# A change to a kernel

A Trainium2 kernel in raw Bass. Each change is traced through the code before it is run; then its result is given, and at the end why.

## The kernel

This version passes the check below. Parts that the changes do not touch are left out, as marked.

~~~python
from contextlib import ExitStack
import numpy as np
import concourse.bass as bass
from concourse import mybir
F32 = mybir.dt.float32
I32 = mybir.dt.int32
U32 = mybir.dt.uint32
BF16 = mybir.dt.bfloat16
F32R = mybir.dt.float32r
ALU = mybir.AluOpType
ACT = mybir.ActivationFunctionType
AX = mybir.AxisListType.X
P = 128
NB = 16
# ... lines 15 to 21 stand in the diff
L0A = [("wq", 4096), ("wo", 4096), ("wk", 1024), ("wv", 512), ("bq", 32), ("bk", 8),
       ("bv", 512), ("bo", 1), ("sink", 64)]
L0F = [("gk", 16), ("gb", 16), ("w1", 1024), ("w3", 1024), ("w2", 2048), ("sw1", 128),
       ("sw3", 128), ("sw2", 128)]
L1F = [("phi", 2048), ("phib", 2048), ("phic", 16), ("ew", 8192)]
EB = [("eb", 2048)]
SM = [("wlat", 96), ("wq96", 512), ("wk96", 512), ("wv96", 128), ("wproj", 512), ("bproj", 1),
# ... lines 29 to 34 left out
L3F = [("wg", 8), ("w1", 2048), ("w3", 2048), ("w2", 2048)]
PACKS = {"const": CONST, "mods": MODS, "l0a": L0A, "l0f": L0F, "l1f": L1F, "eb": EB, "sm": SM,
         "l2f": L2F, "l3f": L3F}
def width(spec):
    return sum(w for _, w in spec)
class Chain:
    def __init__(self, sem):
        self.sem, self.n = sem, 0
    def then(self, inst):
        inst.then_inc(self.sem, 1)
        self.n += 1
        return self.n
    def hold(self, e):
        if self.n:
            e.wait_ge(self.sem, self.n)
class Sig:
    def __init__(self, sem, base):
        self.sem, self.base = sem, base
    def __call__(self, v):
        return self.sem, self.base + v
def past(e, sig, v):
    if v > 0:
        e.wait_ge(sig.sem, sig.base + v)
def done(inst, sig, when=True):
    if when:
        inst.then_inc(sig.sem, 1)
class Region:
    def __init__(self, ap, width_):
        self.ap, self.w, self.at = ap, width_, 0
    def get(self, n):
        a = self.at
        self.at += n
        assert self.at <= self.w, (self.at, self.w)
        return self.ap[:, a:a + n]
    def many(self, n, w):
        return [self.get(w) for _ in range(n)]
def views(tile, spec, at=0):
# ... lines 72 to 84 left out
        sem, base = k.counted[key]
# ... lines 86 to 88 left out
def setup(nc, ctx, dram, out):
# ... lines 90 to 92 left out
    sem = lambda n: ctx.enter_context(nc.semaphore(n))
    one = lambda n: Sig(sem(n), 0)
    k.cd, k.cp, k.ca, k.cq = (Chain(sem(f"s_{n}")) for n in ("dve", "pe", "act", "pool"))
# ... lines 96 to 100 left out
    sb = lambda n, w: ctx.enter_context(nc.sbuf_tensor(n, [P, w], F32))
    k.X = sb("X", 4096)
    k.HT = sb("HT", 4096)
    k.W1 = sb("W1", width(L1F))
    k.W2 = sb("W2", width(L2F))
    k.W3 = sb("W3", width(SM))
    k.C_tile = sb("C", width(CONST))
    k.C = views(k.C_tile, CONST)
# ... lines 109 to 115 stand in the diff
    k.s_aggr, k.s_h, k.s_turned, k.s_xn = one("s_aggr"), one("s_h"), one("s_turned"), one("s_xn")
    k.s_var, k.s_std = one("s_var"), one("s_std")
# ... lines 118 to 120 left out
    k.bank = [ctx.enter_context(nc.psum_tensor(f"ps{i}", [P, 512], F32)) for i in range(8)]
# ... lines 122 to 125 left out
def transpose(k, e, out, in_):
    return e.transpose(out, in_, k.C["ident"])
def stats(k, e, i):
    n = k.n_stats
    k.n_stats += 1
    st = k.st6[:, 6 * (n % 4):6 * (n % 4) + 6]
    past(e, k.s_aggr, n - 3)
    k.cd.then(e.bn_stats(st, k.X[:, i * 128:(i + 1) * 128]))
    k.cd.hold(e)
    e.bn_aggr(k.MV[:, 2 * i:2 * i + 2], st).then_inc(k.s_aggr.sem, 1)
# ... lines 136 to 139 left out
    r.at = width(MODS)
# ... lines 141 to 176 left out
    c.then(e.scalar_tensor_tensor(out=b, in0=g, scalar=-1.0, in1=g, op0=ALU.mult, op1=ALU.max))
# ... lines 178 to 183 left out
    g.l, g.no = l, no
    g.col = k.modT[:, 96 * l + 80:96 * l + 96]
    return g
def gate_rows_pe(k, g, e):
    for h in range(4):
        past(e, k.s_rows, 4 * g.no + h - 1)
        for j in range(4):
            b = 4 * h + j
            done(e.matmul(k.bank[7 - h % 2][:, 128 * j:128 * j + 128], g.col[:, b:b + 1].broadcast_to([P, 128]),
                          k.C["ident"], start=True, stop=True), k.s_row, j == 3)
def gate_rows_act(k, g, e):
# ... lines 195 to 206 stand in the diff
    return n
def layernorm_dve(k, n, e, *ends):
    e.wait_ge(*k.s_aggr(32 * (n.no + 1)))
# ... lines 210 to 216 stand in the diff
        if i > 7:
            e.wait_ge(*k.s_turned(32 * n.no + i - 7))
        e.tensor_scalar(n.xn[i % 8], k.X[:, i * 128:(i + 1) * 128], n.mean[:, i:i + 1], n.rstd[:, i:i + 1],
                        ALU.subtract, ALU.mult).then_inc(k.s_xn.sem, 1)
def layernorm_pe(k, n, e, logits=None):
    for i in range(NT):
        c, j = divmod(i, 4)
        e.wait_ge(*k.s_xn(32 * n.no + i + 1))
        if c > 3:
            e.wait_ge(*k.s_h(16 * n.no + 2 * (c - 3)))
        transpose(k, e, k.bank[c % 4][:, 128 * j:128 * j + 128], n.xn[i % 8]).then_inc(k.s_turned.sem, 1)
        if logits is not None and c > 1 and j % 2:
            logits(2 * (c - 2) + j // 2)
# ... lines 230 to 241 stand in the diff
    a = K()
    a.l, a.w, a.t_w, a.no = l, w, t_w, no
    a.nG, a.HG, a.d, a.CH = 8, 8, 64, 4
    a.scale = a.d ** -0.5
    a.groups, a.units = NB * a.nG, 2 * NB * a.nG
    R, G, W = Region(k.T, TW), Region(k.gbbc, 2048), Region(k.W3, width(SM))
# ... lines 248 to 257 left out
    a.yT = G.get(256)
    a.nsink = R.get(64)
    b_ = k.bank
    a.Sb, a.Tb, a.Ob, a.side, a.acc = b_[0:3], b_[3:5], b_[5], b_[6], b_[7]
    a.uses = {}
    for n in range(a.groups):
        for part in ("q0", "kv", "q1"):
# ... lines 265 to 272 left out
def attention_rounds(a):
    for i in range(a.units + 6):
        at = lambda lag: i - lag if 0 <= i - lag < a.units else None
        n, odd = divmod(i, 2)
        ahead = n + 1 if n + 1 < a.groups else None
# ... lines 278 to 351 left out
    for step in ("q0", "kv", "q1"):
        project(step, 0)
    for i, at, odd, ahead, n in attention_rounds(a):
# ... lines 355 to 378 left out
    s, w, c_ = a.s, a.w, k.cd
# ... lines 380 to 382 left out
    e.scalar_tensor_tensor(out=a.isold, in0=k.C["ident"], scalar=-NEG, in1=k.C["mwin"][:, 0:128], op0=ALU.mult,
                           op1=ALU.add).then_inc(s["part"].sem, 1)
    e.tensor_tensor(a.isnew, k.C["ident"], k.C["tri"], ALU.add).then_inc(s["part"].sem, 1)
# ... lines 386 to 406 left out
                            a.side[:, 256:512].rearrange("p (t w) -> p t w", t=2), bv, ALU.add).then_inc(s["free"].sem, 1)
# ... lines 408 to 416 left out
        sm, mx = a.Sm[i % 2], a.mxs[i % 4]
# ... lines 418 to 457 left out
    for step in ("kv", "q1"):
        project(step, 0)
    for i, at, odd, ahead, n in attention_rounds(a):
# ... lines 461 to 491 left out
                e.tensor_scalar(a.yT, a.acc[:, 0:256], w["bo"], ga, ALU.add, ALU.mult).then_inc(s["y"].sem, 1)
            if ahead is not None and ahead % 2 == 0:
                project("kv", ahead)
def attention_act(k, a, e):
# ... lines 496 to 498 left out
    def project(n):
# ... lines 500 to 502 left out
        for c in range(2):
            done(e.activation(a.qT[n % 2][:, 256 * c:256 * c + 256], a.side[:, 256 * c:256 * c + 256], ACT.Identity,
                              bias=w["bq"][:, 4 * g + c:4 * g + c + 1], scale=1.0), s["free"], c == 1)
    def weights(i, first, last):
        for x in range(first, last):
            c = 4 + x if x < 4 else x - 4
            at, w_ = 128 * x, 128
            done(e.activation(a.Pr[i % 4][:, at:at + w_], a.Sm[i % 2][:, at:at + w_], ACT.Exp,
                              bias=a.ngs[i % 4][:, c:c + 1], scale=a.scale,
                              accum_out=a.dens[i % 4][:, c:c + 1]), s["exps"], x == 7)
    def turned(i):
# ... lines 514 to 528 left out
    for i, at, odd, ahead, n in attention_rounds(a):
# ... lines 530 to 547 left out
def attention_pool(k, a, e):
    s = a.s
    e.wait_ge(*k.s_h(16 * a.no + 16))
    e.wait_ge(*a.t_w)
    for pt in a.PT:
        e.memset(pt[:, 0:1024], 0.0).then_inc(s["zero"].sem, 1)
    for i in range(a.units):
        e.wait_ge(*s["inv"](i + 1))
        for at, c in ((0, 4), (512, 0)):
            pr = a.Pr[i % 4][:, at:at + 512].rearrange("p (h t) -> p h t", h=4)
# ... lines 558 to 566 stand in the diff
    a.qT, a.kT = ([k.QK[:, 512 * i + 2560 * j:512 * i + 2560 * j + 512] for i in range(5)] for j in range(2))
    R, G = Region(k.T, TW), Region(k.gbbc, 2048)
    a.PT = R.many(2, 2048)
    a.oT, a.va = R.many(2, 1024), R.many(2, 1024)
    a.whole, a.mb, a.junk = R.many(2, 512), R.many(2, 256), [k.W2[:, 384 * i:384 * i + 384] for i in range(2)]
    a.mx, a.rin = R.many(2, 32), R.many(2, 16)
    a.pick, a.hb = R.get(256).bitcast(BF16), R.get(16).bitcast(BF16)
# ... lines 574 to 589 stand in the diff
    yield "wo", 0
    for s in range(-9, a.slots + 9):
        if 0 <= s < a.slots:
# ... lines 593 to 604 stand in the diff
            n = (s + ahead) // 4
            if 0 <= n < NB and (step != "lat" or a.causal):
                yield step, n
# ... lines 608 to 611 left out
def heads_room(a, e, step, n):
    u = a.uses[step, n]
    past(e, a.s["free1" if u % 2 else "free0"], u // 2)
    return a.side[u % 2]
def heads_filled(a, e, step, n):
    u = a.uses[step, n]
    e.wait_ge(*a.s["side"](u + 1))
    return a.side[u % 2], a.s["free1" if u % 2 else "free0"]
# ... lines 620 to 641 stand in the diff
                    r = slice(32 * g, 32 * g + 32)
                    if kt == 0:
# ... lines 644 to 650 left out
        elif step in ("near0", "near1"):
# ... lines 652 to 678 left out
        elif step in ("lat", "q0", "q1", "k0", "k1", "v"):
# ... lines 680 to 705 left out
        elif step in ("nat0", "nat1"):
# ... lines 707 to 726 left out
        elif step == "out":
            o = heads_room(a, e, step, n)
            e.wait_ge(*heads_taken(a, "wo", 0))
            e.wait_ge(*heads_taken(a, "back", n))
            e.matmul(o[:, 0:256], a.wo, a.oc[n % 2], start=True, stop=True).then_inc(s["side"].sem, 1)
        else:
            o = heads_room(a, e, step, n)
            e.wait_ge(*heads_taken(a, "out", n))
# ... lines 735 to 744 stand in the diff
    for x in a.rows[0] + a.rows[1]:
        c_.then(e.memset(x, 0.0))
    c_.hold(e)
    turned = k.C["ident"].rearrange("p (g c d) -> p c g d", g=2, c=2)
# ... lines 749 to 752 left out
    c_.then(e.tensor_scalar(a.bga, k.modT[:, 96 * a.l + 32:96 * a.l + 48], w["bo"], None, ALU.mult))
    c_.hold(e)
# ... lines 755 to 763 stand in the diff
                g = 2 * int(step[4]) + p
                e.wait_ge(*s["near"](4 * n + g + 1))
# ... lines 766 to 774 left out
        elif step in PARTS and not a.causal:
            j, m = int(step[1]), 4 * n + PARTS.index(step)
            past(e, s["low"], m - 1)
            o, free = heads_filled(a, e, step, n)
            bias = w[f"b{step[0]}3"][:, 2 * j:2 * j + 2].unsqueeze(2).broadcast_to([P, 2, 256])
            e.tensor_tensor(a.whole[m % 2].rearrange("p (c t) -> p c t", c=2), o[:, :].rearrange("p (c t) -> p c t", c=2),
                            bias, ALU.add).then_inc(free.sem, 1)
        elif step == "mb":
            mb = a.mb[n % 2].rearrange("p (x w) -> p x w", w=32)
# ... lines 784 to 791 left out
            e.tensor_tensor(mb[:, :, 1:8:2], m3, mb[:, :, 0:8:2], ALU.subtract).then_inc(s["mb"].sem, 1)
        elif step == "pv":
# ... lines 794 to 796 left out
            o, free = heads_filled(a, e, step, n)
            e.tensor_copy(a.oT[b % 2][:, 256 * c:256 * c + 256], o[:, 0:256]).then_inc(free.sem, 1)
        elif step == "v":
# ... lines 800 to 802 left out
            o, free = heads_filled(a, e, step, n)
# ... lines 804 to 810 left out
        elif step in ("nat0", "nat1"):
            qt = int(step[3])
            o3 = a.oN[n % 2][:, 128 * qt:128 * qt + 128].rearrange("p (h w) -> p h w", w=8)
            if n >= 2:
                e.wait_ge(*filled("back", n - 2))
            o, free = heads_filled(a, e, step, n)
# ... lines 817 to 821 left out
        elif step == "wo":
            o, free = heads_filled(a, e, step, n)
            e.tensor_copy(a.wo, o[:, 0:128]).then_inc(free.sem, 1)
        elif step == "x":
            x = k.X[:, n * 256:n * 256 + 256]
            o, free = heads_filled(a, e, step, n)
            e.tensor_tensor(x, x, o[:, 0:256], ALU.add).then_inc(free.sem, 1)
        elif step == "stats":
# ... lines 830 to 842 stand in the diff
                e.wait_ge(*s["far"](4 * n + g + 1))
                e.activation(a.PT[n % 2][:, 512 * g:512 * g + 256 + a.w1], a.far[g][:, 0:256 + a.w1], ACT.Exp, bias=0.0,
                             scale=a.scale).then_inc(s["exp"].sem, 1)
        elif step == "lat":
            if n >= 2:
                e.wait_ge(*filled("v", n - 2))
            o, free = heads_filled(a, e, step, n)
            e.activation(a.lats[n % 2][0:96, :], o[0:96, 0:256], ACT.Copy, bias=0.0, scale=1.0).then_inc(free.sem, 1)
        elif step in PARTS:
# ... lines 852 to 856 left out
            if a.causal:
                past(e, s["low"], m - 1)
                o, free = heads_filled(a, e, step, n)
# ... lines 860 to 865 left out
        elif step == "mt":
            past(e, s["far"], 16 * (n - 1))
            o, free = heads_filled(a, e, step, n)
            e.activation(a.mT[n % 2], o[:, 0:256], ACT.Copy, bias=0.0, scale=1.0).then_inc(free.sem, 1)
        elif step == "out":
# ... lines 871 to 874 left out
            o, free = heads_filled(a, e, step, n)
            e.activation(a.yT[n % 2], o[:, 0:256], ACT.Identity, bias=a.bga[:, n:n + 1],
                         scale=k.modT[:, 96 * a.l + 32 + n:96 * a.l + 33 + n]).then_inc(free.sem, 1)
        elif step == "back":
            if n >= 2:
# ... lines 880 to 895 stand in the diff
            if a.causal:
                e.wait_ge(*heads_taken(a, step, n))
            else:
                e.wait_ge(*s["high"](m + 1))
            e.tensor_tensor(dst, a.whole[m % 2], dst.bitcast(F32), ALU.subtract).then_inc(s["low"].sem, 1)
        elif step == "far" and a.causal:
            e.wait_ge(*s["exp"](4 * n + 4))
            p4 = a.PT[n % 2].rearrange("p (g t q) -> p g t q", g=4, q=128)[:, :, 0:4:2, :]
            e.affine_select(p4, p4, [[0, 4], [0, 2], [1, 128]], ALU.is_ge, 0.0, base=0,
                            channel_multiplier=-1).then_inc(s["kept"].sem, 1)
# ... lines 906 to 931 left out
    f.comb = v3(r.get(NT * 16), 16)
    n0 = r.at
    f.g = big.get(512), big.get(512), r.get(128), r.get(128), r.get(512), r.get(512), r.get(32), r.get(256).bitcast(BF16)
    f.C = big.get(4096).bitcast(BF16)
    f.one, f.row, f.later = [r.get(64).bitcast(BF16) for _ in range(2)], r.get(64).bitcast(BF16), r.get(256).bitcast(BF16)
    r.at = n0
# ... lines 938 to 941 left out
        e.tensor_scalar(one, k.C["ident"], by, None, ALU.mult).then_inc(f.s["ready"].sem, 1)
# ... lines 943 to 963 left out
    s, m, g, gr, x_, wt, den, C = f.g
# ... lines 965 to 1008 left out
    c.then(q.scalar_tensor_tensor(out=wt, in0=f.ranks[:, :], scalar=4.0, in1=m, op0=ALU.is_lt, op1=ALU.mult))
# ... lines 1010 to 1016 left out
    q.tensor_tensor(f.comb[:, :, 0:16], by_token(wt), bc(den, 16), ALU.mult).then_inc(f.s["comb"].sem, 1)
GATE_UNITS = {0: 3, 3: 4, 7: 5, 11: 6}
GATE_TAKEN = {0: 0, 3: 1, 7: 2, 11: 3, 15: 4}
FOLD_LAG = 10
def fold_plan(k, l, no, gate, t_w, r):
    f = K()
    f.l, f.no, f.gate, f.t_w = l, no, gate, t_w
    f.w = views(k.W2, L0F)
    big = Region(k.W1, width(L1F))
    gate_groups_plan(k, f, r, big)
    r.at = 1024
# ... lines 1028 to 1034 stand in the diff
               down=72, sum=8, scaled=64, ct=8, ctp=8, folded=1)
    f.d_co = [Sig(k.dsem[n], 16) for n in ("x", "l0f")]
# ... lines 1037 to 1044 left out
    for B in range(8):
# ... lines 1046 to 1058 left out
    B, x = divmod(u - FOLD_LAG, 9)
    return (B + 1,) if x == 2 and 1 <= B < 7 else ()
def fold_pe(k, f, e):
# ... lines 1062 to 1064 left out
    for u in range(72 + FOLD_LAG):
# ... lines 1066 to 1068 left out
        if u < 72:
            B, x_e = divmod(u, 9)
# ... lines 1071 to 1074 left out
            e.matmul(k.bank[2 * (u % 2)][:, :], w1, x, start=True, stop=True).then_inc(s["gated"].sem, 1)
            past(e, s["hidden"], u - 1)
            e.matmul(k.bank[2 * (u % 2) + 1][:, :], w3, x, start=True, stop=True).then_inc(s["lifted"].sem, 1)
        for g in fold_turns(u):
# ... lines 1079 to 1091 stand in the diff
                e.wait_ge(*s["folded"](1))
            e.wait_ge(*(s["scaled"](8 * B + x_e + 1) if x_e < 8 else s["hidden"](d + 1)))
            w2 = f.w2[:, x_e, 0] if x_e < 8 else w["sw2"]
# ... lines 1095 to 1114 stand in the diff
        e.wait_ge(*s["silu"](u + 1))
        e.wait_ge(*s["lifted"](u + 1))
        past(e, s["down"], u + 1 - len(f.h))
        e.tensor_tensor(f.h[u % len(f.h)], k.bank[2 * (u % 2) + 1][:, :], f.sg[u % 2], ALU.mult).then_inc(s["hidden"].sem, 1)
    def scale(u):
        B, x_e = divmod(u, 9)
# ... lines 1121 to 1126 left out
        e.tensor_tensor(hh, hh, f.cB[n % 3], ALU.mult).then_inc(s["scaled"].sem, 1)
# ... lines 1128 to 1133 left out
        e.tensor_tensor(rows(t), rows(f.acc[B % 2][:, :]), g, ALU.mult).then_inc(s["sum"].sem, 1)
# ... lines 1135 to 1144 left out
    for u in range(FOLD_LAG, 72 + FOLD_LAG + 1):
        if u - FOLD_LAG + 2 < 72:
# ... lines 1147 to 1168 stand in the diff
    f.s = sems(k, "f", logits=1, gexp=1, comb=1, ready=19, beats=15, ranked=1, gated=u, lifted=u, silu=u, hidden=u, half=8,
               down=u, sum=u + 8, scaled=24, tox=8, ct=8, ctp=8)
# ... lines 1171 to 1175 left out
    B, x = divmod(u - MOE_LAG, 16)
    return (B + 1,) if x == 4 and 0 <= B < 7 else ()
def moe_pe(k, f, e):
    s, w, l, E = f.s, f.w, f.l, f.E
    for sem, v in f.ends:
        e.wait_ge(sem, v)
    for u in range(8 * E + MOE_LAG):
# ... lines 1183 to 1185 left out
        if u < 8 * E:
            B, x_e = divmod(u, E)
# ... lines 1188 to 1190 left out
            e.matmul(k.bank[2 * (u % 2)][:, :], w1, x, start=True, stop=True).then_inc(s["gated"].sem, 1)
            past(e, s["hidden"], u - 1)
            e.matmul(k.bank[2 * (u % 2) + 1][:, :], w3, x, start=True, stop=True).then_inc(s["lifted"].sem, 1)
        for g in moe_turns(u):
            if g == 0:
# ... lines 1196 to 1201 stand in the diff
            d = u - MOE_LAG
# ... lines 1203 to 1208 stand in the diff
                for j in range(4):
                    i = 4 * B + j
                    done(e.matmul(f.yb[(v - 1) % 3][:, 128 * j:128 * j + 128], f.cT[0:16, 128 * i:128 * i + 128],
                                  w["b2"][0:16, :], start=True, stop=True), s["half"], j == 3)
            past(e, s["sum"], v - 2)
            e.wait_ge(*s["hidden"](d + 1))
# ... lines 1215 to 1236 stand in the diff
        e.wait_ge(sem, v)
    def hidden(u):
        x_e = u % E
        e.wait_ge(*s["silu"](u + 1))
        e.wait_ge(*s["lifted"](u + 1))
        past(e, s["down"], u + 1 - len(f.h))
        e.scalar_tensor_tensor(out=f.h[u % len(f.h)], in0=k.bank[2 * (u % 2) + 1][:, :], scalar=w["b3"][:, x_e:x_e + 1],
                               in1=f.sg[u % 3], op0=ALU.add, op1=ALU.mult).then_inc(s["hidden"].sem, 1)
# ... lines 1245 to 1247 left out
    e.wait_ge(*s["comb"](1))
    at = [None] * 4
# ... lines 1250 to 1255 stand in the diff
        v = d + B + 1
        if x_e == 0:
            e.wait_ge(*s["half"](B + 1))
            past(e, s["tox"], B - 1)
            e.tensor_copy(A, f.yb[(v - 1) % 3][:, :]).then_inc(s["sum"].sem, 1)
            at = [s["sum"](v)] * 4
        e.wait_ge(*s["down"](d + 1))
        for j in range(4):
# ... lines 1264 to 1267 left out
            if j == 3:
                m.then_inc(s["sum"].sem, 1)
# ... lines 1270 to 1286 stand in the diff
            o = f.ym[B % 2][:, 256 * hb:256 * hb + 256]
            e.wait_ge(*s["sum"](v + 1))
            past(e, s["tox"], B - 1)
            e.tensor_tensor(o.rearrange("p (t d) -> p t d", t=2),
                            f.acc[B % 2][:, 256 * hb:256 * hb + 256].rearrange("p (t d) -> p t d", t=2), g,
                            ALU.mult).then_inc(s["scaled"].sem, 1)
            x = k.X[:, 256 * b:256 * b + 256]
            e.wait_ge(*s["scaled"](3 * B + (3 if hb else 1)))
            e.tensor_tensor(x, x, o, ALU.add).then_inc(s["tox" if hb else "scaled"].sem, 1)
def pick_plan(k, l, no, gate, t_w, r):
    f = K()
    f.l, f.no, f.gate, f.t_w = l, no, gate, t_w
    f.w = views(k.W1, L3F)
    f.hrow, f.flat = k.hrow, k.out.rearrange("b t d -> (b t) d")
    f.S, f.Y, f.A, f.E0 = r.many(4, 256)
    f.sg, f.kk, f.t, f.cd, f.pr, f.thr, f.mx, f.need, f.c8, f.top = r.many(10, 8)
# ... lines 1303 to 1312 left out
    free = Region(k.W1[:, width(L3F):width(L1F)], width(L1F) - width(L3F))
# ... lines 1314 to 1343 left out
    for sem, v in f.ends:
# ... lines 1345 to 1387 left out
                     stop=True).then_inc(s["gated"].sem, 1)
            past(e, s["hidden"], u - 1)
            e.matmul(k.bank[2 * (u % 2) + 1][:, :], w["w3"][:, 128 * u:128 * u + 128], f.xT[x % 2], start=True,
                     stop=True).then_inc(s["lifted"].sem, 1)
# ... lines 1392 to 1402 left out
    for sem, v in f.ends:
# ... lines 1404 to 1417 left out
    e.activation(f.E0, f.E0, ACT.Exp, bias=0.0, scale=1.0).then_inc(s["gexp"].sem, 1)
# ... lines 1419 to 1428 left out
                         scale=1.0).then_inc(s["silu"].sem, 1)
def pick_dve(k, f, q):
    c_, s, banks = k.cd, f.s, (k.bank[5], k.bank[6])
    S, Y, A, E0 = f.S, f.Y, f.A, f.E0
    sg, kk, t, cd, pr, thr, mx, need, c8 = f.sg, f.kk, f.t, f.cd, f.pr, f.thr, f.mx, f.need, f.c8
    e_t = lambda ap: ap.rearrange("p (t e) -> p e t", e=8)
    over = lambda ap: ap.unsqueeze(1).broadcast_to([P, NT, 8])
    for sem, v in f.ends:
# ... lines 1437 to 1444 left out
    q.tensor_scalar(f.top[0:8, 0:8], k.C["ident"][0:8, 0:8], thr[0:8, 0:1], None, ALU.mult).then_inc(s["asked"].sem, 1)
# ... lines 1446 to 1497 left out
    B = f.slot
# ... lines 1499 to 1507 left out
    c_.then(q.scalar_tensor_tensor(out=Y, in0=Y, scalar=1.0, in1=B, op0=ALU.add, op1=ALU.mult))
# ... lines 1509 to 1519 left out
    at = lambda ap: ap.rearrange("p (t h e) -> p t h e", h=4, e=8)
# ... lines 1521 to 1561 left out
            q.tensor_tensor(f.h[u % 4], k.bank[2 * (u % 2) + 1][:, :], f.sil[u % 3], ALU.mult).then_inc(s["hidden"].sem, 1)
# ... lines 1563 to 1610 left out
    f.no, f.w, f.t_w = no, views(k.W1, L1F), t_w
# ... lines 1612 to 1618 left out
    f.E = r.many(2, 2048) + [f.yt, k.W2[:, 4096:6144]]
    f.bias, f.eighths = k.QK[0:16, 0:2048], k.QK[0:16, 2048:2176]
    r.at = n1
# ... lines 1622 to 1625 left out
    r.at = n1
    f.ET = [r.get(8192), f.w["ew"]]
    rw.at = 0
    f.dl, f.mT = rw.many(2, 512), rw.get(512)
    f.mb, f.yo, f.all = rw.many(2, 512), rw.many(2, 512), rw.many(2, 512)
# ... lines 1631 to 1639 left out
    for sem, v in f.t_w:
        e.wait_ge(sem, v)
def soft_pe(k, f, e):
    s, w, bank = f.s1, f.w, k.bank
# ... lines 1644 to 1685 left out
    turn = bank[7]
# ... lines 1687 to 1699 left out
        B, t = divmod(n, 16)
# ... lines 1701 to 1716 left out
                     start=(c == 0), stop=(c == 15)).then_inc(s["comb"].sem, 1)
# ... lines 1718 to 1728 left out
    s, w, bank, c_ = f.s1, f.w, k.bank, k.cd
    turn = bank[7]
# ... lines 1731 to 1770 left out
    e.tensor_scalar(f.sd, mv2[:, :, 1], 1e-5, None, ALU.add).then_inc(s["stats"].sem, 1)
# ... lines 1772 to 1788 left out
        B, t = divmod(n, 16)
# ... lines 1790 to 1813 left out
    s, w, bank = f.s1, f.w, k.bank
# ... lines 1815 to 1844 left out
        e.activation(f.mb[B % 2], bank[7][:, :], ACT.Copy).then_inc(s["mb"].sem, 1)
# ... lines 1846 to 1848 left out
        B, t = divmod(n, 16)
# ... lines 1850 to 1883 left out
        B, t = divmod(n, 16)
        E = f.ET[B % 2]
# ... lines 1886 to 1894 left out
            m.then_inc(s["added"].sem, 1)
# ... lines 1896 to 1900 left out
    f.no, f.w, f.t_w = no, w, t_w
    r, r1, rw = Region(k.T, TW), Region(k.W1, width(L1F)), Region(k.W2, width(L2F))
# ... lines 1903 to 2282 left out
def program(nc, dram, out, phases):
    ctx = ExitStack()
    with ctx:
        k = setup(nc, ctx, dram, out)
        d = {n: (s, 16) for n, s in k.dsem.items()}
        sm = views(k.W3, SM)
# ... lines 2289 to 2315 stand in the diff
        @block.sync
        def _(e):
            load(k, e, "const", k.C_tile)
            load(k, e, "mods", k.T)
            e.dma_start(k.X[:, :], dram["x"][:, :]).then_inc(k.dsem["x"], 16)
            load(k, e, "l0a", k.W1)
            load(k, e, "l0f", k.W2)
            e.wait_ge(*done_by(1))
# ... lines 2324 to 2330 stand in the diff
            e.wait_ge(*done_by(5))
# ... lines 2332 to 2337 stand in the diff
                        k.X[:, :].rearrange("p (i d) -> p i d", d=128)).then_inc(k.dsem["out"], 16)
            e.wait_ge(*d["l2f"])
# ... lines 2340 to 2345 left out
        def _(e):
            modulation_pe(k, mod, e)
            layernorm_pe(k, ln[0], e)
            attention_pe(k, a0, e)
# ... lines 2350 to 2357 stand in the diff
            rwkv_pe(k, f2, e)
# ... lines 2359 to 2366 stand in the diff
        @block.vector
        def _(e):
            modulation_dve(k, mod, e)
            e.wait_ge(*d["x"])
            for i in range(NT):
                stats(k, e, i)
            layernorm_dve(k, ln[0], e, k.s_mod(1))
# ... lines 2374 to 2389 stand in the diff
        def _(e):
            modulation_act(k, mod, e)
            layernorm_act(k, ln[0], e)
# ... lines 2393 to 2419 stand in the diff
    q, kk = p[:, None], np.arange(128)[None, :]
    neg = np.float32(NEG)
# ... lines 2422 to 2537 left out
~~~

## The check

Each version is built for the chip and then run in the instruction-level simulator with its race detector on. The run must end, and the outputs must be finite and agree with the reference within bounds. A version can fail by a data race, a semaphore race, a deadlock, NaN or inf, wrong values, a read of memory that it has not written, or a refusal by the build. The simulator fills memory that was never written with NaN and refuses most reads of bytes that still belong to an earlier tile. The race detector takes semaphore waits and drains, with what follows from them, as order. Queue order serves between TensorE's matmuls and transposes, except in the row-tile case below; on another engine it does not order a compute instruction's write after an earlier compute instruction's read, whatever the distance. It also counts as data races, when nothing orders them, two engines on one PSUM bank and 32-partition quadrant, reads included; two matmuls from different row tiles of one tiling mode into one bank and quadrant; and two Pool instructions in which different Q7 cores both read or both write the same 16 partitions, the cores being counted from each operand's start partition. A wait on an engine's compute instruction covers its earlier compute instructions. Most reads of SBUF or PSUM bytes last written under another tensor's name are refused, padding included.

## Change 1, to the kernel above

~~~diff
--- before.py
+++ after.py
@@ -15,7 +15,7 @@
 NT = 32
 PHASES = (0, 7)
 NEG = -1e30
-TW = 11036
+TW = 11028
 CONST = [("ident", 128), ("mwin", 256), ("mcaus", 256), ("ones", 128), ("tri", 128),
          ("same32", 128), ("sel32", 128), ("lev", 8 * 128), ("split", 4)]
 MODS = [(f"{n}{l}", w) for l in range(4) for n, w in (("c", 16), ("w", 768))]
@@ -109,7 +109,7 @@
     k.modT = sb("modT", 4 * 96)
     k.gbbc = sb("gbbc", 2048)
     k.MV = sb("MV", 64)
-    k.rs = sb("rs", 64)
+    k.rs = sb("rs", 68)
     k.T = sb("T", TW)
     k.QK = ctx.enter_context(nc.sbuf_tensor("QK", [P, 5120], F32R))
     k.st6 = sb("st6", 24)
@@ -195,12 +195,12 @@
     for h in range(4):
         e.wait_ge(*k.s_row(4 * g.no + h + 1))
         e.activation(k.gbbc[:, 512 * h:512 * h + 512], k.bank[7 - h % 2][:, :], ACT.Copy).then_inc(k.s_rows.sem, 1)
-def layernorm_plan(k, l, sub, no, region):
+def layernorm_plan(k, l, sub, no, region, th=None):
     n = K()
-    n.no, n.s_c = no, 96 * l + 48 * sub
+    n.no, n.s_c, n.th = no, 96 * l + 48 * sub, th
     n.var = k.MV[:, :].rearrange("p (t c) -> p t c", c=2)[:, :, 1]
     n.mean = k.MV[:, :].rearrange("p (t c) -> p t c", c=2)[:, :, 0]
-    n.rstd, n.v1 = k.rs[:, 0:32], k.rs[:, 32:64]
+    n.rstd, n.v1, n.v2 = k.rs[:, 0:32], k.rs[:, 32:64], k.rs[:, 64:68]
     n0 = region.at
     n.xn = region.many(8, 128)
     region.at = n0
@@ -210,7 +210,7 @@
     for s, v in ends:
         e.wait_ge(s, v)
     e.tensor_scalar(n.v1, n.var, 1e-5, None, ALU.add).then_inc(k.s_var.sem, 1)
-    e.wait_ge(*k.s_std(n.no + 1))
+    e.wait_ge(*k.s_std(n.th + 1))
     k.cd.then(e.reciprocal(n.rstd, n.v1))
     k.cd.hold(e)
     for i in range(NT):
@@ -230,12 +230,46 @@
     for b in range(12, 16) if logits is not None else ():
         logits(b)
 def layernorm_act(k, n, e):
-    e.wait_ge(*k.s_var(n.no + 1))
+    e.wait_ge(*k.s_var(n.th + 1))
     e.activation(n.v1, n.v1, ACT.Sqrt, bias=0.0, scale=1.0).then_inc(k.s_std.sem, 1)
     for b in range(NB):
         c = b // 2
         e.wait_ge(*k.s_turned(32 * n.no + 4 * c + 4))
         e.activation(k.HT[:, b * 256:(b + 1) * 256], k.bank[c % 4][:, (b % 2) * 256:(b % 2) * 256 + 256], ACT.Identity,
+                     scale=k.modT[:, n.s_c + 16 + b:n.s_c + 17 + b],
+                     bias=k.modT[:, n.s_c + b:n.s_c + b + 1]).then_inc(k.s_h.sem, 1)
+ROOTS = 3
+def group_root_dve(k, n, e, B, part):
+    c, at = k.cd, slice(4 * B, 4 * B + 4)
+    v, y, t = n.v1[:, at], n.rstd[:, at], n.v2
+    if part == 0:
+        e.wait_ge(*k.s_aggr(32 * n.no + 4 * B + 4))
+        c.then(e.tensor_scalar(v, n.var[:, at], 1e-5, None, ALU.add))
+        c.hold(e)
+        c.then(e.tensor_scalar(y.bitcast(I32), v.bitcast(I32), -0.5, 1597463007.0, ALU.mult, ALU.add))
+        c.hold(e)
+    c.then(e.tensor_tensor(t, y, y, ALU.mult))
+    c.hold(e)
+    c.then(e.tensor_tensor(t, t, v, ALU.mult))
+    c.hold(e)
+    c.then(e.tensor_scalar(t, t, -0.5, 1.5, ALU.mult, ALU.add))
+    c.hold(e)
+    c.then(e.tensor_tensor(y, y, t, ALU.mult))
+    c.hold(e)
+def group_rows_dve(k, n, e, B, js):
+    for j in js:
+        i = 4 * B + j
+        past(e, k.s_turned, (32 * n.no + i - 7) if i > 7 else 0)
+        e.tensor_scalar(n.xn[i % 8], k.X[:, i * 128:(i + 1) * 128], n.mean[:, i:i + 1], n.rstd[:, i:i + 1],
+                        ALU.subtract, ALU.mult).then_inc(k.s_xn.sem, 1)
+def group_turn_pe(k, n, e, B, bank):
+    for j in range(4):
+        e.wait_ge(*k.s_xn(32 * n.no + 4 * B + j + 1))
+        transpose(k, e, bank[:, 128 * j:128 * j + 128], n.xn[(4 * B + j) % 8]).then_inc(k.s_turned.sem, 1)
+def group_out_act(k, n, e, B, bank):
+    e.wait_ge(*k.s_turned(32 * n.no + 4 * B + 4))
+    for b in (2 * B, 2 * B + 1):
+        e.activation(k.HT[:, b * 256:(b + 1) * 256], bank[:, (b % 2) * 256:(b % 2) * 256 + 256], ACT.Identity,
                      scale=k.modT[:, n.s_c + 16 + b:n.s_c + 17 + b],
                      bias=k.modT[:, n.s_c + b:n.s_c + b + 1]).then_inc(k.s_h.sem, 1)
 def attention_plan(k, l, no, w, t_w):
@@ -558,9 +592,10 @@
             e.tensor_tensor(pr, pr, a.rins[i % 4][:, c:c + 4].unsqueeze(2).broadcast_to([P, 4, 128]),
                             ALU.mult).then_inc(s["norm"].sem, 1)
 PARTS = ("q0", "k0", "q1", "k1")
-def heads_plan(k, l, no, causal, w, t_w):
+AHEAD_UNITS = 9
+def heads_plan(k, l, no, causal, w, t_w, norm):
     a = K()
-    a.l, a.no, a.causal, a.w, a.t_w = l, no, causal, w, t_w
+    a.l, a.no, a.causal, a.w, a.t_w, a.norm = l, no, causal, w, t_w, norm
     a.scale = 8 ** -0.5
     a.slots = 4 * NB
     a.w1 = 128 if causal else 256
@@ -574,16 +609,22 @@
     a.wo, a.msel, a.rows = R.get(128), R.get(4), [R.many(2, 32) for _ in range(2)]
     a.bga = R.get(16)
     a.mT = [R.get(128).bitcast(BF16) for _ in range(2)]
-    a.oN, a.oc, a.yT, a.lats = G.many(2, 256), G.many(2, 256), G.many(2, 256), G.many(2, 256)
-    a.far, a.near, a.side = k.bank[0:4], k.bank[4:6], k.bank[6:8]
+    a.lats, a.oN, a.oc, a.yT = G.many(2, 256), G.many(2, 256), G.many(2, 256), G.many(2, 256)
+    a.near, a.side, a.far = k.bank[0:2], k.bank[2:4], k.bank[4:8]
+    a.steps = list(heads_steps(a))
+    a.ahead = a.steps.index(("far", 0))
     a.uses = {}
-    for step in heads_steps(a):
-        if step[0] not in ("far", "near0", "near1", "mb", "warm", "stats"):
+    for step in a.steps:
+        if step[0] not in ("far", "near0", "near1", "mb", "norm", "stats"):
             a.uses[step] = len(a.uses)
     n = len(a.uses)
     a.s = sems(k, "h", side=n, free0=(n + 1) // 2, free1=n // 2, far=4 * a.slots, near=4 * a.slots, max=4 * a.slots,
                exp=4 * a.slots, kept=a.slots, high=0 if causal else 4 * NB, low=4 * NB, mb=NB, ready=5)
     return a
+def heads_ahead(a, i):
+    return a.steps[a.ahead * i // AHEAD_UNITS:a.ahead * (i + 1) // AHEAD_UNITS]
+def heads_rest(a):
+    return a.steps[a.ahead:]
 def heads_steps(a):
     misc = {0: (("q0", 8), ("k0", 8), ("stats", -12)), 1: (("out", -9), ("nat0", -5), ("nat1", -5)),
             2: (("mt", 2), ("q1", 6), ("k1", 6)), 3: (("v", 1), ("back", -7), ("x", -11), ("lat", 9))}
@@ -593,12 +634,14 @@
             yield "far", s
         if s % 4 == 2 and 0 <= s + 2 < a.slots:
             yield "mb", (s + 2) // 4
-        if s < 0:
-            yield "warm", 4 if s == -6 else 1
         if 0 <= s + 6 < a.slots:
             yield "near0", s + 6
         if 0 <= s - 1 < a.slots:
             yield "pv", s - 1
+        if 0 <= s < ROOTS + 2:
+            yield "norm", s
+        if s == ROOTS + 2:
+            yield "ht", 7
         for i, (step, ahead) in enumerate(misc[s % 4]):
             if i == 1 and 0 <= s + 6 < a.slots:
                 yield "near1", s + 6
@@ -620,22 +663,24 @@
 def heads_taken(a, step, n):
     u = a.uses[step, n]
     return a.s["free1" if u % 2 else "free0"](u // 2 + 1)
-def heads_pe(k, a, e):
+def heads_pe(k, a, e, steps):
     s, w = a.s, a.w
     e.wait_ge(*a.t_w)
-    for step, n in heads_steps(a):
-        if step == "warm":
-            e.wait_ge(*k.s_h(16 * a.no + 16))
-            for i in range(n):
-                e.matmul(a.far[i][:, :], k.C["ident"], k.HT[:, 512 * i:512 * i + 512], start=True, stop=True)
-        elif step in ("mb", "stats"):
+    for step, n in steps:
+        if step in ("mb", "stats", "norm"):
             pass
+        elif step == "ht":
+            group_turn_pe(k, a.norm, e, n, heads_room(a, e, step, n))
+            e.wait_ge(*k.s_turned(32 * a.no + 4 * n + 4))
+            e.nop().then_inc(s["side"].sem, 1)
         elif step == "far":
             b, c = divmod(n, 4)
             q, kk, m, at = *heads_part(a, n), a.mT[b % 2], 256 * (c % 2)
             e.wait_ge(*heads_taken(a, "mt", b))
             if n == 0:
                 e.wait_ge(*s["ready"](5))
+                for sem, v in a.emptied:
+                    e.wait_ge(sem, v)
             for kt in range(2):
                 q0 = 256 - a.w1 if kt else 0
                 for g in range(4):
@@ -735,10 +780,8 @@
             for j in range(2):
                 done(transpose(k, e, o[:, 128 * j:128 * j + 128], a.yT[n % 2][:, 128 * j:128 * j + 128]), s["side"],
                      j == 1)
-def heads_dve(k, a, e):
+def heads_enter_dve(k, a, e):
     s, w, c_ = a.s, a.w, k.cd
-    filled = lambda step, n: s["side"](a.uses[step, n] + 1)
-    e.wait_ge(*k.s_h(16 * a.no + 16))
     e.wait_ge(*a.t_w)
     c_.then(e.tensor_reduce(a.msel, k.C["ident"].rearrange("p (g x t) -> p x g t", g=4, t=2)[:, 0:4, :, :],
                             mybir.AxisListType.XY, ALU.add))
@@ -755,9 +798,21 @@
     for c in range(4):
         done(e.tensor_scalar(a.pick[:, 128 * c:128 * c + 128], k.C["ones"], a.msel[:, c:c + 1], -1.0, ALU.mult, ALU.mult),
              s["ready"], c == 3)
+def heads_dve(k, a, e, steps):
+    s, w, c_ = a.s, a.w, k.cd
+    filled = lambda step, n: s["side"](a.uses[step, n] + 1)
     e.wait_ge(*s["ready"](5))
-    for step, n in heads_steps(a):
-        if step in ("near0", "near1"):
+    for step, n in steps:
+        if step == "norm":
+            if n == 0:
+                for i in a.unread:
+                    e.wait_ge(*a.added)
+                    stats(k, e, i)
+            if n < ROOTS:
+                group_root_dve(k, a.norm, e, 7, n)
+            else:
+                group_rows_dve(k, a.norm, e, 7, ((0, 1), (2, 3))[n - ROOTS])
+        elif step in ("near0", "near1"):
             b, c = divmod(n, 4)
             mx = a.mx[b % 2].rearrange("p (q g c) -> p q g c", q=2, g=4)
             for p in range(2):
@@ -830,13 +885,17 @@
             e.wait_ge(*heads_taken(a, "x", n))
             stats(k, e, 2 * n)
             stats(k, e, 2 * n + 1)
-def heads_act(k, a, e):
+def heads_act(k, a, e, steps):
     s, w = a.s, a.w
     filled = lambda step, n: s["side"](a.uses[step, n] + 1)
-    e.wait_ge(*k.s_h(16 * a.no + 16))
     e.wait_ge(*a.t_w)
-    for step, n in heads_steps(a):
-        if step == "far":
+    for step, n in steps:
+        if step == "ht":
+            o, free = heads_filled(a, e, step, n)
+            group_out_act(k, a.norm, e, n, o)
+            e.wait_ge(*k.s_h(16 * a.no + 2 * n + 2))
+            e.nop().then_inc(free.sem, 1)
+        elif step == "far":
             if n >= 2:
                 e.wait_ge(*filled("pv", n - 2))
             for g in range(4):
@@ -880,16 +939,17 @@
                 e.wait_ge(*filled("out", n - 2))
             o, free = heads_filled(a, e, step, n)
             e.activation(a.oc[n % 2], o[:, 0:256], ACT.Copy, bias=0.0, scale=1.0).then_inc(free.sem, 1)
-def heads_pool(k, a, e):
+def heads_enter_pool(k, a, e):
     s = a.s
-    e.wait_ge(*k.s_h(16 * a.no + 16))
-    e.wait_ge(*a.t_w)
+    e.wait_ge(*a.begin)
     for i in range(2):
         k.cq.then(e.memset(a.va[i], 0.0))
         k.cq.hold(e)
         e.memset(a.va[i].rearrange("p (h w) -> p h w", w=32)[:, :, 8:9], 1.0).then_inc(s["ready"].sem, 1)
         e.memset(a.mb[i], 0.0).then_inc(s["ready"].sem, 1)
-    for step, n in heads_steps(a):
+def heads_pool(k, a, e, steps):
+    s = a.s
+    for step, n in steps:
         if step in PARTS:
             j, m = int(step[1]), 4 * n + PARTS.index(step)
             dst = (a.qT if step[0] == "q" else a.kT)[(2 * n + j) % 5]
@@ -1028,7 +1088,8 @@
     f.cB, f.t, f.cT = r.many(3, 512), r.many(2, 512), r.many(2, 512)
     f.sg = r.many(2, 512)
     f.h = big.many(FOLD_LAG + 2, 512)
-    f.acc, f.turn = (k.bank[4], k.bank[5]), (k.bank[6], k.bank[7])
+    f.big = big
+    f.acc, f.turn, f.turned = (k.bank[4], k.bank[5]), k.bank[6], k.bank[7]
     f.w2 = f.w["w2"].rearrange("p (x r d) -> p x r d", x=8, r=2)
     f.crow = k.crow
     f.s = sems(k, "f", logits=1, gexp=1, comb=1, ready=19, beats=15, ranked=1, gated=72, lifted=72, silu=72, hidden=72,
@@ -1079,13 +1140,16 @@
             if g == 0:
                 e.wait_ge(*s["comb"](1))
                 e.wait_ge(*k.s_rows(4 * f.gate.no + 4))
-            past(e, s["ct"], g - 1)
+            past(e, s["ct"], g)
             for j in range(4):
-                done(transpose(k, e, f.turn[g % 2][0:16, 128 * j:128 * j + 128], f.comb[:, 4 * g + j, :]), s["ctp"], j == 3)
+                done(transpose(k, e, f.turn[0:16, 128 * j:128 * j + 128], f.comb[:, 4 * g + j, :]), s["ctp"], j == 3)
         d = u - FOLD_LAG
         if d >= 0:
             B, x_e = divmod(d, 9)
             hh = f.h[d % len(f.h)]
+            if x_e == 7 and B:
+                past(e, k.s_h, (16 * f.norm.no + 2 * B - 2) if B > 1 else 0)
+                group_turn_pe(k, f.norm, e, B - 1, f.turned)
             if x_e == 0:
                 past(e, s["sum"], B - 1)
             if d == 0:
@@ -1095,20 +1159,32 @@
             for j in range(4):
                 done(e.matmul(f.acc[B % 2][:, 128 * j:128 * j + 128], hh[:, 128 * j:128 * j + 128], w2,
                               start=(x_e == 0 and j == 0), stop=(x_e == 8 and j == 3)), s["down"], j == 3)
+        i = u - 72 - FOLD_LAG + AHEAD_UNITS
+        if i == 0:
+            e.wait_ge(*s["hidden"](72))
+        if i >= 0:
+            heads_pe(k, f.after, e, heads_ahead(f.after, i))
 def fold_act(k, f, e):
     s = f.s
     gate_groups_act(k, f, e)
     gate_rows_act(k, f.gate, e)
-    for u in range(72):
-        e.wait_ge(*s["gated"](u + 1))
-        past(e, s["hidden"], u - 1)
-        e.activation(f.sg[u % 2], k.bank[2 * (u % 2)][:, :], ACT.Silu, bias=0.0, scale=1.0).then_inc(s["silu"].sem, 1)
+    for u in range(72 + FOLD_LAG):
+        if u < 72:
+            e.wait_ge(*s["gated"](u + 1))
+            past(e, s["hidden"], u - 1)
+            e.activation(f.sg[u % 2], k.bank[2 * (u % 2)][:, :], ACT.Silu, bias=0.0, scale=1.0).then_inc(s["silu"].sem, 1)
         for g in fold_turns(u):
             e.wait_ge(*s["ctp"](g + 1))
             if g > 1:
                 e.wait_ge(*f.d_co[g % 2](16 * (g // 2)))
-            e.activation(f.cT[g % 2][0:16, :], f.turn[g % 2][0:16, :], ACT.Copy, bias=0.0,
+            e.activation(f.cT[g % 2][0:16, :], f.turn[0:16, :], ACT.Copy, bias=0.0,
                          scale=1.0).then_inc(s["ct"].sem, 1)
+        B, x_e = divmod(u - FOLD_LAG, 9)
+        if x_e == 8 and B >= 1:
+            group_out_act(k, f.norm, e, B - 1, f.turned)
+        i = u - 72 - FOLD_LAG + AHEAD_UNITS
+        if i >= 0:
+            heads_act(k, f.after, e, heads_ahead(f.after, i))
 def fold_dve(k, f, e):
     s, c_ = f.s, k.cd
     def hidden(u):
@@ -1147,22 +1223,32 @@
             scale(u - FOLD_LAG + 2)
         if u < 72:
             hidden(u)
+        if u == 72:
+            heads_enter_dve(k, f.after, e)
         B, x_e = divmod(u - FOLD_LAG, 9)
-        if x_e == 0 and B:
+        if B and x_e == 0:
             end(B - 1)
+        elif B and x_e in (2, 3, 4):
+            group_root_dve(k, f.norm, e, B - 1, x_e - 2)
+        elif B and x_e in (5, 6):
+            group_rows_dve(k, f.norm, e, B - 1, ((0, 1), (2, 3))[x_e - 5])
+        i = u - 72 - FOLD_LAG + AHEAD_UNITS
+        if 0 <= i < AHEAD_UNITS:
+            heads_dve(k, f.after, e, heads_ahead(f.after, i))
 def fold_pool(k, f, e):
     gate_groups_pool(k, f, e)
     e.wait_ge(*f.t_w)
     e.tensor_tensor(f.w2[:, :, 0], f.w2[:, :, 0], f.w2[:, :, 1], ALU.add).then_inc(f.s["folded"].sem, 1)
-MOE_LAG = 7
+MOE_LAG = 10
 def moe_plan(k, l, no, gate, t_w, r):
     f = K()
     f.l, f.no, f.gate, f.t_w = l, no, gate, t_w
     f.w = views(k.W2, L2F)
-    big = Region(k.W1[:, width(L3F):width(L1F)], width(L1F) - width(L3F))
+    big = Region(k.W1, width(L1F))
     gate_groups_plan(k, f, r, big)
     r.at += 2048
-    f.sg, f.h, f.acc, f.ym = r.many(3, 512), r.many(MOE_LAG + 2, 512), r.many(2, 512), r.many(2, 512)
+    f.sg, f.xn, f.ym = r.many(3, 512), Region(r.get(1024), 1024), r.many(2, 512)
+    f.h, f.acc = big.many(MOE_LAG + 2, 512), big.many(2, 512)
     f.yb, f.turn, f.E = k.bank[4:7], k.bank[7], 16
     f.cT = big.ap[:, 1024:5120]
     u = 8 * f.E
@@ -1196,6 +1282,7 @@
                 e.wait_ge(*s["comb"](1))
                 e.wait_ge(*k.s_rows(4 * f.gate.no + 4))
             past(e, s["ct"], g)
+            past(e, k.s_h, (16 * f.norm.no + 2 * g - 4) if g > 2 else 0)
             for j in range(4):
                 done(transpose(k, e, f.turn[0:16, 128 * j:128 * j + 128], f.comb[:, 4 * g + j, :]), s["ctp"], j == 3)
         if u >= MOE_LAG:
@@ -1203,6 +1290,10 @@
             B, x_e = divmod(d, E)
             hh = f.h[d % len(f.h)]
             v = d + B + 1
+            if x_e == 13 and B:
+                e.wait_ge(*s["ct"](min(B + 2, 8)))
+                past(e, k.s_h, (16 * f.norm.no + 2 * B - 2) if B > 1 else 0)
+                group_turn_pe(k, f.norm, e, B - 1, f.turn)
             if x_e == 0:
                 past(e, s["sum"], v - 3)
                 e.wait_ge(*s["ct"](B + 1))
@@ -1215,22 +1306,34 @@
             for j in range(4):
                 done(e.matmul(f.yb[v % 3][:, 128 * j:128 * j + 128], hh[:, 128 * j:128 * j + 128],
                               w["w2"][:, 128 * x_e:128 * x_e + 128], start=True, stop=True), s["down"], j == 3)
+        i = u - 8 * E - MOE_LAG + AHEAD_UNITS
+        if i == 0:
+            e.wait_ge(*s["hidden"](8 * E))
+        if i >= 0:
+            heads_pe(k, f.after, e, heads_ahead(f.after, i))
 def moe_act(k, f, e):
     s, w, l, E = f.s, f.w, f.l, f.E
     gate_groups_act(k, f, e)
     gate_rows_act(k, f.gate, e)
     for sem, v in f.ends:
         e.wait_ge(sem, v)
-    for u in range(8 * E):
+    for u in range(8 * E + MOE_LAG):
         x_e = u % E
-        e.wait_ge(*s["gated"](u + 1))
-        past(e, s["hidden"], u - 2)
-        e.activation(f.sg[u % 3], k.bank[2 * (u % 2)][:, :], ACT.Silu,
-                     bias=w["b1"][:, x_e:x_e + 1], scale=1.0).then_inc(s["silu"].sem, 1)
+        if u < 8 * E:
+            e.wait_ge(*s["gated"](u + 1))
+            past(e, s["hidden"], u - 2)
+            e.activation(f.sg[u % 3], k.bank[2 * (u % 2)][:, :], ACT.Silu,
+                         bias=w["b1"][:, x_e:x_e + 1], scale=1.0).then_inc(s["silu"].sem, 1)
         for g in moe_turns(u):
             e.wait_ge(*s["ctp"](g + 1))
             e.activation(f.cT[0:16, 512 * g:512 * g + 512], f.turn[0:16, :], ACT.Copy, bias=0.0,
                          scale=1.0).then_inc(s["ct"].sem, 1)
+        B, x_e = divmod(u - MOE_LAG, E)
+        if x_e == 14 and B >= 1:
+            group_out_act(k, f.norm, e, B - 1, f.turn)
+        i = u - 8 * E - MOE_LAG + AHEAD_UNITS
+        if i >= 0:
+            heads_act(k, f.after, e, heads_ahead(f.after, i))
 def moe_dve(k, f, e):
     s, w, l, E, c_ = f.s, f.w, f.l, f.E, k.cd
     for sem, v in f.ends:
@@ -1250,6 +1353,8 @@
     for u in range(MOE_LAG, 8 * E + MOE_LAG):
         if u < 8 * E:
             hidden(u)
+        if u == 8 * E:
+            heads_enter_dve(k, f.after, e)
         d = u - MOE_LAG
         B, x_e = divmod(d, E)
         A = f.acc[B % 2]
@@ -1270,17 +1375,26 @@
                 at[j] = s["sum"](v + 1)
             else:
                 at[j] = (c_.sem, c_.then(m))
-        if x_e == E - 1:
-            for hb in range(2):
-                e.wait_ge(*s["tox"](B + 1)) if hb else e.wait_ge(*s["scaled"](3 * B + 2))
-                stats(k, e, 4 * B + 2 * hb)
-                stats(k, e, 4 * B + 2 * hb + 1)
+        if B and 2 <= x_e < 6:
+            e.wait_ge(*s["tox"](B))
+            stats(k, e, 4 * B + x_e - 6)
+        elif B and 6 <= x_e < 9:
+            group_root_dve(k, f.norm, e, B - 1, x_e - 6)
+        elif B and 9 <= x_e < 13:
+            group_rows_dve(k, f.norm, e, B - 1, (x_e - 9,))
+        i = u - 8 * E - MOE_LAG + AHEAD_UNITS
+        if i >= 0:
+            heads_dve(k, f.after, e, heads_ahead(f.after, i))
 def moe_pool(k, f, e):
     s, E, l = f.s, f.E, f.l
     gate_groups_pool(k, f, e)
     e.wait_ge(*k.s_rows(4 * f.gate.no + 4))
     for B in range(8):
         v = B * E + E + B
+        if B == 7:
+            heads_enter_pool(k, f.after, e)
+            for i in range(AHEAD_UNITS):
+                heads_pool(k, f.after, e, heads_ahead(f.after, i))
         for hb in range(2):
             b = 2 * B + hb
             g = k.gbbc[:, 128 * b:128 * b + 128].unsqueeze(1).broadcast_to([P, 2, 128])
@@ -2289,27 +2403,30 @@
         mod = modulation_plan(k)
         r = lambda: Region(k.T, TW)
         ln = [None] * 8
-        ln[0] = layernorm_plan(k, 0, 0, 0, r())
+        ln[0] = layernorm_plan(k, 0, 0, 0, r(), 0)
         a0 = attention_plan(k, 0, 0, views(k.W1, L0A), d["l0a"])
         r1 = r()
         g0 = gate_rows_plan(k, 0, 0)
-        ln[1] = layernorm_plan(k, 0, 1, 1, r1)
+        ln[1] = layernorm_plan(k, 0, 1, 1, r1, 1)
         f0 = fold_plan(k, 0, 1, g0, d["l0f"], r1)
-        ln[2] = layernorm_plan(k, 1, 0, 2, r())
-        a1 = heads_plan(k, 1, 2, True, dict(sm, wo=sm["wproj"], bo=sm["bproj"]), d["sm"])
-        ln[3] = layernorm_plan(k, 1, 1, 3, r())
+        ln[2] = f0.norm = layernorm_plan(k, 1, 0, 2, f0.big)
+        a1 = f0.after = heads_plan(k, 1, 2, True, dict(sm, wo=sm["wproj"], bo=sm["bproj"]), d["sm"], ln[2])
+        a1.begin, a1.emptied, a1.unread = f0.s["lifted"](60), (f0.s["sum"](8), k.s_h(16 * 2 + 14)), ()
+        ln[3] = layernorm_plan(k, 1, 1, 3, r(), 2)
         f1 = soft_plan(k, 3, d["l1f"], d["l0f"])
-        ln[4] = layernorm_plan(k, 2, 0, 4, r())
+        ln[4] = layernorm_plan(k, 2, 0, 4, r(), 3)
         f2 = rwkv_plan(k, 4, sm, d["sm"], d["l1f"], d["l0f"])
         r1 = r()
         g2 = gate_rows_plan(k, 2, 1)
-        ln[5] = layernorm_plan(k, 2, 1, 5, r1)
+        ln[5] = layernorm_plan(k, 2, 1, 5, r1, 4)
         f3 = moe_plan(k, 2, 5, g2, d["l2f"], r1)
-        ln[6] = layernorm_plan(k, 3, 0, 6, r())
-        a3 = heads_plan(k, 3, 6, False, dict(sm, wo=sm["o3"], bo=sm["bo3"]), d["sm"])
+        ln[6] = f3.norm = layernorm_plan(k, 3, 0, 6, f3.xn)
+        a3 = f3.after = heads_plan(k, 3, 6, False, dict(sm, wo=sm["o3"], bo=sm["bo3"]), d["sm"], ln[6])
+        a3.begin, a3.emptied = f3.s["lifted"](116), (f3.s["sum"](8 * 17), k.s_h(16 * 6 + 14))
+        a3.unread, a3.added = range(28, 32), f3.s["tox"](8)
         r1 = r()
         g3 = gate_rows_plan(k, 3, 2)
-        ln[7] = layernorm_plan(k, 3, 1, 7, r1)
+        ln[7] = layernorm_plan(k, 3, 1, 7, r1, 5)
         f4 = pick_plan(k, 3, 7, g3, d["l3f"], r1)
         done_by = lambda sub: k.s_aggr(32 * (sub + 1))
         block = ctx.enter_context(nc.Block())
@@ -2324,7 +2441,7 @@
             load(k, e, "sm", k.W3)
             fold_rows(k, f0, e)
             e.wait_ge(*d["l0a"])
-            e.wait_ge(*done_by(2))
+            e.wait_ge(*k.s_h(16 * 2 + 16))
             load(k, e, "l1f", k.W1)
             e.wait_ge(*f1.s1["gather"](NT))
             load(k, e, "eb", f1.eb)
@@ -2332,6 +2449,7 @@
             e.wait_ge(*d["l0f"])
             load(k, e, "l2f", k.W2)
             e.wait_ge(*d["l1f"])
+            e.wait_ge(*k.s_h(16 * 6 + 16))
             load(k, e, "l3f", k.W1)
             e.wait_ge(*done_by(7))
             e.dma_start(out.rearrange("b (t p) d -> p (b t) d", p=128),
@@ -2350,8 +2468,7 @@
             layernorm_pe(k, ln[1], e, logits_pe(k, f0, e))
             gate_rows_pe(k, g0, e)
             fold_pe(k, f0, e)
-            layernorm_pe(k, ln[2], e)
-            heads_pe(k, a1, e)
+            heads_pe(k, a1, e, heads_rest(a1))
             layernorm_pe(k, ln[3], e)
             soft_pe(k, f1, e)
             layernorm_pe(k, ln[4], e)
@@ -2359,8 +2476,7 @@
             layernorm_pe(k, ln[5], e, logits_pe(k, f3, e))
             gate_rows_pe(k, g2, e)
             moe_pe(k, f3, e)
-            layernorm_pe(k, ln[6], e)
-            heads_pe(k, a3, e)
+            heads_pe(k, a3, e, heads_rest(a3))
             layernorm_pe(k, ln[7], e, logits_pe(k, f4, e))
             gate_rows_pe(k, g3, e)
             pick_pe(k, f4, e)
@@ -2374,16 +2490,14 @@
             attention_dve(k, a0, e)
             layernorm_dve(k, ln[1], e)
             fold_dve(k, f0, e)
-            layernorm_dve(k, ln[2], e)
-            heads_dve(k, a1, e)
+            heads_dve(k, a1, e, heads_rest(a1))
             layernorm_dve(k, ln[3], e)
             soft_dve(k, f1, e)
             layernorm_dve(k, ln[4], e)
             rwkv_dve(k, f2, e)
             layernorm_dve(k, ln[5], e)
             moe_dve(k, f3, e)
-            layernorm_dve(k, ln[6], e)
-            heads_dve(k, a3, e)
+            heads_dve(k, a3, e, heads_rest(a3))
             layernorm_dve(k, ln[7], e)
             pick_dve(k, f4, e)
         @block.scalar
@@ -2393,27 +2507,26 @@
             attention_act(k, a0, e)
             layernorm_act(k, ln[1], e)
             fold_act(k, f0, e)
-            layernorm_act(k, ln[2], e)
-            heads_act(k, a1, e)
+            heads_act(k, a1, e, heads_rest(a1))
             layernorm_act(k, ln[3], e)
             soft_act(k, f1, e)
             layernorm_act(k, ln[4], e)
             rwkv_act(k, f2, e)
             layernorm_act(k, ln[5], e)
             moe_act(k, f3, e)
-            layernorm_act(k, ln[6], e)
-            heads_act(k, a3, e)
+            heads_act(k, a3, e, heads_rest(a3))
             layernorm_act(k, ln[7], e)
             pick_act(k, f4, e)
         @block.gpsimd
         def _(e):
             attention_pool(k, a0, e)
             fold_pool(k, f0, e)
-            heads_pool(k, a1, e)
+            heads_enter_pool(k, a1, e)
+            heads_pool(k, a1, e, a1.steps)
             soft_pool(k, f1, e)
             rwkv_pool(k, f2, e)
             moe_pool(k, f3, e)
-            heads_pool(k, a3, e)
+            heads_pool(k, a3, e, heads_rest(a3))
             pick_pool(k, f4, e)
 def _constants():
     p = np.arange(128)
~~~

### Trace

1. Hunks in order.
 - `TW` 11036→11028, and `rs` 64→68 words.
 - `layernorm_plan` gains `th` and `v2`. `s_var` and `s_std` are now counted by `th`.
 - New group helpers: `group_root_dve` (MV, rs), `group_rows_dve` (X→xn, `s_xn`), `group_turn_pe` (xn→a bank, `s_turned`), `group_out_act` (bank→HT, `s_h`).
 - `heads_plan`: `lats` moves first in gbbc. Banks become near 0-1, side 2-3, far 4-7. The step list splits into ahead and rest.
 - `heads_steps`: "warm" goes, "norm" (s=0..4) and "ht" (s=5) come. The `s_h(+16)` entry waits go.
 - Fold: one turn bank (6), bank 7 for the norm, xn in `f.big`, heads steps in the last 9 units.
 - MoE: lag 10, `h` and `acc` move to W1, xn moves within `k.T`, stats move later, heads steps in the last 9 units.
 - `program`: plans, `begin`/`emptied`/`unread`, the l1f and l3f load waits, and the calls.

2. Sqrt counters. Full layernorms remain for ln 0, 1, 3, 4, 5 and 7, with `th` 0..5. Each makes one `s_var` and one `s_std` increment, so `s_std(n.th + 1)` asks for 1..6 in turn. This closes.

3. Root arithmetic. Part 0 reads `v` as int32 and computes -0.5·i + 1597463007, written as int32, which is the usual inverse-root guess. VectorE computes in fp32, so at about 1e9 the rounding is tens of units, harmless to a guess. Parts 0, 1 and 2 each give one Newton step, three in all. Every instruction is followed by `c.hold(e)`. Part 0 waits `s_aggr(32 * n.no + 4 * B + 4)`, which covers MV. `v2` is written before it is read. No fault.

4. W1 space in fold. `big` takes 512+512+4096 = 5120, then 12·512 gives 11264, then xn 1024 gives 12288. L1F is 2048+2048+16+8192 = 12304, so it fits. The l1f load now waits `s_h(48)`, after the last transpose of xn. MoE: 5120 + 6144 + 2·512 = 12288 also fits. l3f waits `s_h(112)`, which follows `tox(8)` through `a.added`, hence after the `acc` reads. Closes.

5. HT and removed entry waits. Ahead steps read only early batches (q0 at s=-8 and -4 is n=0,1; lat reaches n=2). In `fold_pe` the ahead steps start at u=73. At d=6·9+7=61 (u=71) PE already passed `s_h(32+10)`, so batches 0..9 exist. MoE: ahead starts at u=129; at B=6, x_e=13, d=109 (u=119), PE waited `s_h(96+10)`. Batches 14 and 15 come from "ht" at s=5, long before q0 of n=14 at s=48, and the ACT nop frees the side bank only after its `s_h` wait. Overwriting HT group B-1 follows its FFN reads through `s_turned`. Ordered.

6. PSUM. Could near and side on banks 0-3 meet gated/lifted? PE waits `s["hidden"](72)` or `(8 * E)` at i=0, after both readers. Far on 4-7 waits `a.emptied`: `sum(8)` for fold's acc and `s_h(+14)` for bank 7; MoE's `sum(8*17)` covers yb. Bank 6 in fold was read by ACT for `ct` before those `s_h` increments. The "ht" nop waits for `s_turned` before it increments `side`, so it is no early signal. Closes.

7. gbbc and W2. `lats` sits in gbbc 0..512, gate rows of groups 0 and 1, consumed long before. `junk` is W2 0..768, in fold over `gk`, `gb` and part of `w1`; DVE reaches it after `hidden(72)`, so no gated matmul is left. The L2F layout is left out, so the MoE twin is not judged.

8. T in the MoE window. MoE's `r` starts at 0 (`region.at = n0` restored it). `f.comb` takes 512, then `r.at = n0` and `r.at += 2048`. With nothing before comb, the start is 2560. `f.sg` is 2560..4096, `f.xn` 4096..5120, `ym` 5120..6144. The lines before `f.comb` are left out; call their words δ. The old plan needed δ+512+2048+1536+4608+1024+1024 = 10752+δ ≤ 11036, so δ ≤ 284.

9. Heads in T: `a.PT = R.many(2, 2048)` is 0..4096. `a.oT, a.va = R.many(2, 1024), ...` puts oT[0] at 4096..5120, oT[1] at 5120..6144 and va at 6144..8192. The question is whether xn is dead before oT is written. It is not obviously so: group 7's norm is deferred into the rest steps.

10. Group 7 has i=28..31, and `n.xn[i % 8]` gives xn[4..7] = T 4608+δ..5120+δ. Rows 28 and 29 are written at norm 3 (s=3), rows 30 and 31 at norm 4 (s=4), and they are transposed at "ht" (s=5). Meanwhile `yield "pv", s - 1` precedes norm in each s. At s=1, pv(0) writes oT[0] 0..256, T 4096..4352, below these. At s=3, pv(2) runs `e.tensor_copy(a.oT[b % 2][:, 256 * c:256 * c + 256], o[:, 0:256])` with b=0, c=2, that is T 4608..4864. Next on DVE, norm 3 writes xn[4] and xn[5], T 4608..4864 for δ=0. For any δ up to 284 it still overlaps oT[0]. At s=4 pv(3) writes 4864..5120 and norm 4 writes xn[6] and xn[7] over it.

11. Does anything order the two writes? `group_rows_dve` waits only `s_turned(32*6 + 28 - 7) = 213`, reached by PE in group 5, long before pv(2). The copy increments `free`, which DVE does not wait for before the xn write. `group_root_dve` runs only at norm 0..2, so no hold stands between them. The Trainium skill's VectorE page says the per-op DRAIN is a start gap and not a data-visibility fence. So the pair is two unordered writes of the same bytes.

12. Would ordering rescue it? No. nat0 and nat1 for n=0 come at s=5 and read oT[0], where c=2,3 now hold normalised X rows. Layer 3's first batch would be wrong in any case. For a1 the same steps are safe because its xn is in W1 at 11264..12288.

13. Other places. `heads_enter_pool` memsets va (6144 up) after `lifted(116)`, clear of ym when δ=0. `s_aggr` for ln 6 has 28 stats in MoE plus `range(28, 32)` at norm 0, making 32. PE waits for "ht" rows that DVE issues at s=3 and 4 without needing "ht", so there is no cycle.

14. Weighing: the T overlap of `f.xn` with `a.oT[0]` is certain on every schedule. It is met first as an unordered DVE write over a DVE write while layer 3 attention runs. Wrong values are the second form, should the detector accept DVE queue order between writes. The forecast is a data race.

Verdict before the run: it fails with a data race (chance of passing: 8 in 100).

### Result

The version failed with a data race.

~~~text
RaceCondition: Single-core race (core 0)
WRITE(T) without proper synchronization with prior op WRITE(T) which is DVE instruction #11008, but this WRITE is only synchronized with DVE instructions through #11004.
Prior Instruction I-43135 : DVE TensorCopy wait:S[h_side]>=277 out=[dt.float32@T_set+4608:[[11028, 128], [1, 256]]] in=[dt.float32@ps2_set:[[512, 128], [1, 256]]]  update:S[h_free0]++1
Current Instruction I-43137 : DVE TensorScalarPtr wait:S[s_turned]>=213 out=[dt.float32@T_set+4608:[[11028, 128], [1, 128]]] in=[dt.float32@X_set+3584:[[4096, 128], [1, 128]], dt.float32@MV_set+56:[[64, 128], [2, 1]], dt.float32@rs_set+28:[[68, 128], [1, 1]]] op0=AluOpType.subtract reverse0=False op1=AluOpType.mult reverse1=False apply_transpose=False is_tensor_scalar_addr=False is_scalar_tensor_tensor=False is_tensor_tensor_scan=False negate_second_output=False  update:S[s_xn]++1
~~~

## Trying a fix

Step 10 found this: DVE #11008's copy is `pv` into `oT[0]` at `T_set+4608`, and the write at I-43137 is row 28 into `xn[4]` (X 3584, MV 56, rs 28). As step 12 says, ordering cannot save the values; `f.xn` needs other words than `oT[0]`.

~~~diff
--- before.py
+++ after.py
@@ -1248,5 +1248,5 @@
     gate_groups_plan(k, f, r, big)
     r.at += 2048
-    f.sg, f.xn, f.ym = r.many(3, 512), Region(r.get(1024), 1024), r.many(2, 512)
+    f.sg, f.ym, f.xn = r.many(3, 512), r.many(2, 512), Region(r.get(1024), 1024)
     f.h, f.acc = big.many(MOE_LAG + 2, 512), big.many(2, 512)
     f.yb, f.turn, f.E = k.bank[4:7], k.bank[7], 16
~~~

`ym` takes 4096..5120; `f.xn` takes 5120..6144, under `oT[1]`. DVE has waited for `tox(8)` before `pv` 0 writes over `ym`. `pv` 4 writes only the dead `xn[0]` and `xn[1]`; `pv` 6 reaches `xn[4]` after "ht", ordered by PE's later `side` increments. The total stays at 6144, below `va`. The risk is an earlier user of `ym`'s new words, or a later fault in layer 3 that this one hid. Chance of passing: 86 in 100.

The patched version passed the check.

The run passes, which bears out the swap and shows no fault in layer 3 behind the first; the patched version was not run on a chip. The patch cures the fault: it removes the conflicting placement and adds no wait. `f.xn` still shares words with `a.oT[1]`, so the placement relies on "ht" at s=5 preceding pv(6) at s=7. It gives up nothing of the change's overlap, and no other printed place needs mending.

## Why change 1 failed

The check takes semaphore waits and drains, with what follows from them, as order; DVE queue order alone does not order these two writes. Before the change all of ln[6] ended before the heads began, with entry waits `k.s_h(16 * a.no + 16)`, so no normalised row was still to be written or transposed when attention wrote its scratch.

A chip would be harmed (not run): even in perfect order, normalised rows replace attention output in `oT[0]` before nat at s=5; that read stands in left-out lines.

The trace in hindsight. The forecast was right. Steps 8 to 11 decided it: the T layout, pv(2) at s=3 against xn[4], and the wait that reaches back only to group 5. Step 8 left δ open because lines before `f.comb` are left out; the printed address of xn[4] settles δ = 0. Step 12's nat read of `oT[0]` rests on left-out lines, and no run shows it. Step 7 left the MoE twin of `junk` unjudged because the L2F layout is left out; the patched version's pass, with that placement unchanged, shows no objection there.

To carry over. When the tail of one phase is deferred into the next phase's steps, lay out both phases' scratch regions in words and check each deferred buffer against every buffer the next phase writes before the tail ends.
